# A change to a kernel

A Trainium2 kernel in raw Bass. Each change is traced through the code before it is run; then its result is given, and at the end why.

## The inputs

The reference program's inputs, by name, type and shape:

~~~text
x: float32 [2, 64, 1024]
ctx_4096: float32 [2, 1024, 1024]
L0_xattn_x1_scale: float32 [1]
L0_xattn_x1_zp: float32 [1]
L0_xattn_x2_scale: float32 [1]
L0_xattn_x2_zp: float32 [1]
L0_attn_wq: float32 [1024, 1024]
L0_attn_bq: float32 [1024]
L0_attn_wk: float32 [1024, 256]
L0_attn_bk: float32 [256]
L0_attn_wv: float32 [1024, 256]
L0_attn_bv: float32 [256]
L0_ffn_A: float32 [64, 16, 1024]
L0_ffn_B: float32 [64, 1024, 16]
L0_ffn_Wr: float32 [64, 1024]
L1_xattn_affine_w: float32 [16]
L1_xattn_affine_b: float32 [1]
L1_attn_Wq: float32 [1024, 1024]
L1_attn_Wk: float32 [1024, 256]
L1_attn_Wv: float32 [1024, 256]
L1_attn_Wo: float32 [1024, 1024]
L1_ffn_route_w: float32 [8, 1024]
L1_ffn_A: float32 [8, 16, 1024]
L1_ffn_Bw: float32 [8, 1024, 16]
~~~

## The kernel

This version passes the check below. Parts that the changes do not touch are left out, as marked.

~~~python
from contextlib import ExitStack
import numpy as np
import concourse.bass as bass
from concourse import mybir
F32 = mybir.dt.float32
BF16 = mybir.dt.bfloat16
U32 = mybir.dt.uint32
ALU = mybir.AluOpType
ACT = mybir.ActivationFunctionType
AX = mybir.AxisListType
P = 128
NB = 2
S = 64
D = 1024
KT = D // P
HALF = 512
H, KV, DH = 32, 8, 32
DKV = KV * DH
# ... lines 19 to 24 stand in the diff
SCALING0 = 2.0
QMAX = 255.0
QMID = 128.0
MAGIC = 12582912.0
# ... lines 29 to 34 stand in the diff
C_ALL = 289
def shape_constants():
# ... lines 37 to 53 left out
def build(nc, A, out):
    with ExitStack() as ctx:
        sems = {}
        def sem(name):
            if name not in sems:
                sems[name] = ctx.enter_context(nc.semaphore(name))
            return sems[name]
        def sb(name, shape, dt=F32):
            return ctx.enter_context(nc.sbuf_tensor(name, shape, dt))
# ... lines 63 to 69 left out
        bufX = sb("bufX", [P, 2048])
        bufY = sb("bufY", [P, 2048])
        bufZ = sb("bufZ", [P, 1280])
        vsb = sb("vsb", [P, NB, DKV])
        hioh = sb("hioh", [P, TILES * NN, HI], BF16)
        knn_d = sb("knn_d", [P, NPTS])
        knn_rows = sb("knn_rows", [P, 2 * NPTS])
        wrT = sb("wrT", [P, KT, EXPERTS])
        cst = sb("cst", [P, C_ALL])
# ... lines 79 to 88 left out
        lof = sb("lof", [P, P])
        loT = sb("loT", [P, P], BF16)
        rt = sb("rt", [P, 6 * EXPERTS])
# ... lines 92 to 106 stand in the diff
        r1, r2, d1, d2, ss = (sc2[:, i:i + 1] for i in range(5))
        dist_ps = ctx.enter_context(nc.psum_tensor("dist_ps", [P, NPTS], F32))
        bank = [dist_ps[:, 0:HALF], dist_ps[:, HALF:NPTS]] + [
            ctx.enter_context(nc.psum_tensor(f"bank{i}", [P, HALF], F32))[:, :] for i in range(2, 8)]
# ... lines 111 to 114 left out
        Wq1 = ard[:, :].rearrange("p (k n) -> p k n", k=KT)
        W0 = are[:, :].rearrange("p (k n) -> p k n", k=KT)
        Wkv1 = are[:, 8192:12288].rearrange("p (k n) -> p k n", k=KT)
        LOb = [are[:, 0:8192].bitcast(BF16), ring[:, :].bitcast(BF16)]
        a1raw = are[:, 8192:9216]
        b1raw = are[:, 9216:10240].rearrange("p (k i r) -> p k i r", k=EXP1, i=8)
        rwraw = are[0:EXP1, 10240:11264]
        wrraw = ard[0:EXPERTS, 0:1024]
        slot = [ring[:, 2048 * i:2048 * i + 2048] for i in range(4)]
        bias = bufY[0:1, 0:1536]
        c1T = xnT[:, :].bitcast(BF16).rearrange("p (k b m) -> p k b m", k=KT, b=NB)
        xnTk = xnT[:, :].rearrange("p (k m) -> p k m", k=KT)
        qT = bufZ[:, 0:1024].rearrange("p (c m) -> p c m", c=8)
# ... lines 128 to 134 stand in the diff
                return (lambda k, h: W0[:, k, h * HALF:(h + 1) * HALF], lambda k: W0[:, k, D:D + DKV],
                        lambda k: W0[:, k, D + DKV:D + 2 * DKV])
            return (lambda k, h: Wq1[:, k, h * HALF:(h + 1) * HALF], lambda k: Wkv1[:, k, 0:DKV],
# ... lines 138 to 144 stand in the diff
        def _(sp):
# ... lines 146 to 174 stand in the diff
                     A["L0_ffn_A"].rearrange("(c k) r d -> (k r) c d", c=KT)[:, 2 * i:2 * i + 2, :], f"ld_a{i}")
            for i in range(4):
                sp.wait_ge(sem("prep_filled"), 4 * i + 4)
                load(slot[i].rearrange("p (k n) -> p k n", k=16),
                     A["L0_ffn_B"].rearrange("k (p i) r -> p k (i r)", i=8)[:, 16 * i:16 * i + 16, :], f"ld_b{i}")
            sp.wait_ge(sem("qkv_done"), 1)
            load(a1raw, A["L1_ffn_A"].rearrange("e r d -> (e r) d"), "ld_f1")
# ... lines 182 to 193 stand in the diff
        @block.tensor
        def _(pe):
            mm, tp = nc.tensor.matmul, nc.tensor.transpose
# ... lines 197 to 209 stand in the diff
                    pe.wait_ge(sem("xn_ready"), 2 * NORM_OF[n] + h + 1)
                    for k in range(4 * h, 4 * h + 4):
# ... lines 212 to 216 left out
                    pe.wait_ge(sem("perm_ready"), g - 15)
# ... lines 218 to 227 left out
            def preps(first, n, banks):
                for i in range(n):
# ... lines 230 to 259 stand in the diff
                pe.wait_ge(sem("rope_done"), 3 * (l + 1))
                for h in range(2):
# ... lines 262 to 264 left out
                for a in range(2):
# ... lines 266 to 294 stand in the diff
                        o = (2 * g + c % 2) * DH
# ... lines 296 to 301 left out
            pe.wait_ge(sem("ld_cst"), 16)
            dist(0)
            pe.wait_ge(sem("ld_wr"), 16)
            for k in range(KT):
# ... lines 306 to 316 stand in the diff
                        m = mm(bank[4 + 2 * b + h][:, :], c1T[:, k, b, :], c2[:, b, k, h * HALF:(h + 1) * HALF],
# ... lines 318 to 344 stand in the diff
            for h in range(2):
                for c in range(4):
                    m = tp(bank[2 + h][:, c * P:(c + 1) * P], xn[:, (4 * h + c) * P:(4 * h + c + 1) * P], ident)
                m.then_inc(sem("hgT_filled"), 1)
# ... lines 349 to 389 stand in the diff
                        m = mm(bank[2 + g % 4][:, kk * 32:(kk + 1) * 32], LOb[b][:, blk * P:(blk + 1) * P],
                               tpart[:, part, 32 * b:32 * b + 32], start=(part == 0), stop=(part == 2))
                m.then_inc(sem("gather_filled"), 1)
            pe.wait_ge(sem("gather_done"), TILES)
            R = bufY[:, 0:D].rearrange("p (u j m) -> p u j m", u=2, j=4)
            for j in range(4):
                for u in range(2):
                    m = tp(bank[j // 2][:, (j % 2) * 256 + u * P:(j % 2) * 256 + (u + 1) * P], R[:, u, j, :], ident)
                if j % 2:
# ... lines 399 to 406 stand in the diff
                    m = tp(bank[2 + h][:, c * P:(c + 1) * P], xn[:, (4 * h + c) * P:(4 * h + c + 1) * P], ident)
# ... lines 408 to 427 left out
        def _(act):
            cp = nc.scalar.copy
# ... lines 430 to 443 left out
                cp(bperm[:, g % 2, :].rearrange("p (i k r) -> p i k r", i=4, k=8), src).then_inc(sem("perm_ready"), 1)
# ... lines 445 to 461 left out
            def attention(l, prep_a, prep_b):
                if prep_a:
                    evac_preps(*prep_a)
                act.wait_ge(sem("qkv_done"), l + 1)
                for b in range(NB):
                    for dup in range(2):
                        cp(vsb[S * dup:S * dup + S, b, :], bank[7][S * b:S * b + S, 0:DKV]).then_inc(sem("v_ready"), 1)
                for h in range(2):
                    act.wait_ge(sem("qT_filled"), 2 * l + h + 1)
                    cp(bufZ[:, h * HALF:(h + 1) * HALF], bank[2 + h][:, :]).then_inc(sem("qkT_ready"), 1)
                act.wait_ge(sem("kT_filled"), l + 1)
                cp(bufZ[:, D:D + 2 * P], bank[6][:, 0:2 * P]).then_inc(sem("qkT_ready"), 1)
                for r in range(4):
                    act.wait_ge(sem("scores_shifted"), 4 * l + r + 1)
# ... lines 476 to 483 stand in the diff
                    cp(bufX[:, r * HALF:(r + 1) * HALF], bank[2 + r][:, :]).then_inc(sem("PT_ready"), 1)
            def load(dst, src, name):
                act.dma_start(dst, src).then_inc(sem(name), 16)
            for i, n in enumerate(("L0_xattn_x1_scale", "L0_xattn_x1_zp", "L0_xattn_x2_scale", "L0_xattn_x2_zp")):
                load(scal[:, i:i + 1], A[n].partition_broadcast(P), "ld_scal")
            load(x[:, :], A["x"].rearrange("b s d -> (b s) d"), "ld_x")
# ... lines 490 to 495 stand in the diff
            act.wait_ge(sem("wrT_filled"), 1)
            cp(wrT[:, :, :].rearrange("p k e -> p (k e)"), bank[6][:, :]).then_inc(sem("wrT_ready"), 1)
# ... lines 498 to 505 left out
            for b in range(NB):
                act.wait_ge(sem("xattn0_filled"), b + 1)
                o, s = S * b, S * (1 - b)
                for h in range(2):
                    nc.scalar.activation(bufX[o:o + S, h * HALF:(h + 1) * HALF], bank[4 + 2 * b + h][s:s + S, :],
                                         ACT.Copy, scale=sc2[s:s + S, 2:3]).then_inc(sem("colsum_ready"), 1)
            act.wait_ge(sem("xattn0_filled"), 2)
            def evac_stage(n):
                for h in range(2):
                    act.wait_ge(sem("xnT_filled"), 2 * n + h + 1)
                    cp(xnT[:, h * HALF:(h + 1) * HALF], bank[2 + h][:, :]).then_inc(sem("xnT_ready"), 1)
            evac_stage(1)
# ... lines 518 to 523 stand in the diff
            for h in range(2):
                act.wait_ge(sem("hgT_filled"), h + 1)
                cp(xnT[:, h * HALF:(h + 1) * HALF], bank[2 + h][:, :]).then_inc(sem("hgT_ready"), 1)
# ... lines 527 to 537 stand in the diff
            act.wait_ge(sem("f1_filled"), 5)
# ... lines 539 to 545 stand in the diff
                act.wait_ge(sem("oT_filled"), h + 1)
                cp(xnT[:, h * HALF:(h + 1) * HALF], bank[2 + h][:, :]).then_inc(sem("oT_ready"), 1)
            evac_stage(4)
            act.wait_ge(sem("whT_filled"), 1)
            cp(xnTk[:, 0, :], bank[7][:, 0:P]).then_inc(sem("whT_ready"), 1)
        @block.vector
        def _(dve):
            v = nc.vector
            chain = [0]
            def link(ins):
                chain[0] += 1
                ins.then_inc(sem("dve_chain"), 1)
# ... lines 558 to 565 stand in the diff
                    ins = v.tensor_scalar(xn[:, c], x[:, c], mv[:, 0:1], rstd[:, 0:1], ALU.subtract, ALU.mult)
                    if n:
                        ins.then_inc(sem("xn_ready"), 1)
                return ins
            def neighbours(t):
                dve.wait_ge(sem("dist_ready"), t + 1)
                pr = v8[:, 0, :], v8[:, 1, :]
                link(v.max(pr[0], dist_ps[:, :]))
                v.max_index(idx[:, t, 0:8], pr[0], dist_ps[:, :])
                ins = v.match_replace(knn_d[:, :], pr[0], dist_ps[:, :], LOWEST)
                ins.then_inc(sem("dist_free"), 1)
                dve.wait_ge(sem("dist_free"), t + 1)
                link(v.max(pr[1], knn_d[:, :]))
                ins = v.max_index(idx[:, t, 8:16], pr[1], knn_d[:, :])
                if t == TILES - 1:
                    ins.then_inc(sem("knn_done"), 1)
                    dve.wait_ge(sem("knn_done"), 1)
                elif t == 7:
                    link(ins)
            def split_index(b):
                ib = idx[:, 8 * b:8 * b + 8, :].rearrange("p t k -> p (t k)")
                if b:
                    dve.wait_ge(sem("loT_ready"), 1)
                link(v.tensor_scalar(lohi[:, :], ib, LO - 1, None, ALU.bitwise_and))
                v.tensor_copy(lof[:, :], lohi[:, :]).then_inc(sem("lo_ready"), 1)
                dve.wait_ge(sem("lo_ready"), b + 1)
                link(v.tensor_scalar(lohi[:, :], ib, 7, None, ALU.logical_shift_right))
                link(v.tensor_tensor(hioh[:, P * b:P * b + P, :], lohi[:, :].unsqueeze(2).to_broadcast([P, P, HI]),
                                     iota8.unsqueeze(1).to_broadcast([P, P, HI]), ALU.is_equal))
            def onehot(q):
                b, c = q // 4, q % 4
                dve.wait_ge(sem("lo_bcast"), q + 1)
                a = LOb[b][:, 4096 * c:4096 * c + 4096]
                v.tensor_scalar(a, a, pcol, None, ALU.is_equal).then_inc(sem("onehot_ready"), 1)
            def round_ctx(i):
                dve.wait_ge(sem("ctx_scaled"), i + 1)
                v.tensor_scalar(slot[i % 4], slot[i % 4], QMAX, MAGIC, ALU.min, ALU.add).then_inc(sem("ctx_rounded"), 1)
            def rope(src, lo, g):
                hd, nr = DH // 2, src.shape[1] // (g * DH)
                ps = src.rearrange("p (r j d) -> p r j d", j=g, d=DH)
# ... lines 606 to 614 left out
            def attention(l, mid, late):
                for h in range(2):
                    dve.wait_ge(sem("q_filled"), 2 * l + h + 1)
                    rope(bank[4 + h], h * HALF, 4)
                    for t in mid[h]:
                        neighbours(t)
                dve.wait_ge(sem("k_filled"), l + 1)
# ... lines 622 to 649 stand in the diff
                for u in range(2):
                    ins = v.tensor_tensor(ov[:, :, u, :], bank[6 + u][:, :].rearrange("p (g d) -> p g d", g=16),
                                          rd[:, :, u].unsqueeze(2).to_broadcast([P, 16, DH]), ALU.mult)
                return ins
            def add_to_x(first, last=False):
# ... lines 655 to 670 stand in the diff
            v.tensor_scalar(sc2[:, 2:3], z1, -1.0, QMID, ALU.mult, ALU.add).then_inc(sem("scal_ready"), 1)
            v.tensor_scalar(sc2[:, 3:4], z2, -1.0, QMID, ALU.mult, ALU.add).then_inc(sem("scal_ready"), 1)
            v.tensor_tensor(sc2[:, 4:5], s1, s2, ALU.mult).then_inc(sem("scal_ready"), 1)
            dve.wait_ge(sem("scal_ready"), 5)
            dve.wait_ge(sem("ld_cst"), 16)
# ... lines 676 to 678 left out
                .then_inc(sem("wsel_ready"), 1)
# ... lines 680 to 686 stand in the diff
            dve.wait_ge(sem("xn_ready"), 2)
# ... lines 688 to 698 stand in the diff
                for h in range(2):
                    dve.wait_ge(sem("colsum_ready"), 2 * b + h + 1)
                    ins = v.scalar_tensor_tensor(out=bufX[o:o + S, D + h * HALF:D + (h + 1) * HALF],
# ... lines 702 to 704 left out
            link(v.scalar_tensor_tensor(out=x[:, :], in0=bufX[:, D:2 * D], scalar=ss, in1=x[:, :], op0=ALU.mult, op1=ALU.add))
# ... lines 706 to 713 stand in the diff
            normalise(2)
# ... lines 715 to 720 left out
            v.tensor_scalar(rstd[:, 2:3], v8[:, 2, 0:1], -1.0, None, ALU.mult).then_inc(sem("route_top"), 1)
# ... lines 722 to 727 stand in the diff
            link(v.reciprocal(sc2[:, 10:11], sc2[:, 9:10]))
            link(v.tensor_scalar(sc2[:, 11:12], sc2[:, 10:11], SCALING0, None, ALU.mult))
            for h in range(2):
# ... lines 731 to 733 left out
                v.tensor_tensor(xn[:, h * HALF:(h + 1) * HALF].rearrange("p (e r) -> p e r", r=RANK),
# ... lines 735 to 743 stand in the diff
                ins = v.scalar_tensor_tensor(out=xv, in0=bank[6 + h][:, :].rearrange("p (i q) -> p i q", i=4),
                                             scalar=sc2[:, 11:12], in1=xv, op0=ALU.mult, op1=ALU.add)
# ... lines 746 to 756 stand in the diff
            link(v.tensor_copy(tpart[:, 0, :], tbl[:, 0, :]))
            link(v.tensor_tensor(tbl[:, 1, :], tbl[:, 0, :], tpart[:, 0, :], ALU.subtract))
# ... lines 759 to 783 stand in the diff
                ins = v.scalar_tensor_tensor(out=xs, in0=bank[h][:, :], scalar=scal[:, 20:21], in1=xs, op0=ALU.add, op1=ALU.add)
                link(ins)
                ins = statistics(h)
            link(ins)
            normalise(4)
            attention(1, [[], [], []], []).then_inc(sem("heads_ready"), 1)
            for h in range(2):
# ... lines 791 to 793 left out
                ins = statistics(h)
# ... lines 795 to 812 left out
                    .then_inc(sem("out_ready"), 1)
# ... lines 814 to 821 stand in the diff
            def power(n):
                pool.wait_ge(sem("stats_ready"), n + 1)
                g.tensor_scalar(veps[:, :], mv[:, 1:2], EPS, None, ALU.add).then_inc(sem("veps_ready"), 1)
                pool.wait_ge(sem("veps_ready"), n + 1)
                g.tensor_tensor(rstd[:, 0:1], veps[:, :], rstd[:, 1:2], ALU.pow).then_inc(sem("rstd_ready"), 1)
            def broadcast_low(b):
                pool.wait_ge(sem("loT_ready"), b + 1)
                pool.wait_ge(sem("qkv_done"), 1) if b == 0 else pool.wait_ge(sem("prep_filled"), 32)
                g.dma_start(lo_scratch[b], loT[:, :]).then_inc(sem("flat_done"), 16)
                pool.wait_ge(sem("flat_done"), 16 * (b + 1))
                g.dma_start(LOb[b][0:1, :], lo_scratch[b].rearrange("p n -> (p n)").unsqueeze(0)).then_inc(sem("row_done"), 16)
                pool.wait_ge(sem("row_done"), 16 * (b + 1))
# ... lines 834 to 840 stand in the diff
                g.tensor_scalar(c2[:, b, 2 * kp:2 * kp + 2, :].rearrange("p k n -> p (k n)"), slot[i % 4], 1.0,
                                -(MAGIC + QMID), ALU.mult, ALU.add).then_inc(sem("c2_ready"), 1)
            power(1)
            power(2)
# ... lines 845 to 850 stand in the diff
        "L0_attn_wq", "L0_attn_bq", "L0_attn_wk", "L0_attn_bk", "L0_attn_wv", "L0_attn_bv",
        "L0_ffn_A", "L0_ffn_B", "L0_ffn_Wr", "L1_xattn_affine_w", "L1_xattn_affine_b",
# ... lines 853 to 866 left out
~~~

## The check

Each version is built for the chip and then run in the instruction-level simulator with its race detector on. The run must end, and the outputs must be finite and agree with the reference within bounds. A version can fail by a data race, a semaphore race, a deadlock, NaN or inf, wrong values, a read of memory that it has not written, or a refusal by the build. The simulator fills memory that was never written with NaN and refuses most reads of bytes that still belong to an earlier tile.

## Change 1, to the kernel above

~~~diff
--- before.py
+++ after.py
@@ -19,6 +19,8 @@
 NPTS = 1024
 NN = 16
 TILES = NB * NPTS // P
+PTP = 64
+KROWS = 24
 LO, HI = 128, 8
 EXPERTS, RANK = 64, 16
 EXP1 = 8
@@ -29,6 +31,7 @@
 EPS = 1e-5
 ATTN_SCALE = float(1.0 / np.sqrt(np.float32(DH)))
 LOWEST = -3.0e38
+ONEHOT_AT = {3: 4, 4: 5, 5: 6, 6: 7}
 MASKED = -1.0e30
 NORM_OF = (0, 1, 2, 4, 5)
 C_ID, C_COS, C_SIN, C_MASK, C_IOTA, C_PCOL, C_SELJ, C_SELK = 0, 128, 160, 192, 256, 264, 265, 273
@@ -92,15 +95,15 @@
         tbl = bufZ[:, 0:192].rearrange("p (t c) -> p t c", t=3)
         tpart = sb("tpart", [P, 3, 64], BF16)
         wsel = sb("wsel", [P, 24])
-        sqp = sb("sqp", [P, 6, 16])
         veps = sb("veps", [P, 1])
+        identb = sb("identb", [P, P], BF16)
+        maskb = sb("maskb", [P, S], BF16)
         bperm = sb("bperm", [P, 2, HALF])
         onesr = bufY[0:1, 1536:1536 + P]
         xout = bufX[:, 0:D]
         ident = cst[:, C_ID:C_ID + P]
         cosb = cst[:, C_COS:C_COS + DH]
         sinb = cst[:, C_SIN:C_SIN + DH]
-        maskb = cst[:, C_MASK:C_MASK + S]
         iota8 = cst[:, C_IOTA:C_IOTA + HI]
         pcol = cst[:, C_PCOL:C_PCOL + 1]
         s1, z1, s2, z2 = (scal[:, i:i + 1] for i in range(4))
@@ -128,7 +131,16 @@
         kTt = bufZ[:, 1024:1280].rearrange("p (a m) -> p a m", a=2)
         PT = bufX[:, :].rearrange("p (r c m) -> p r c m", r=4, c=4)
         BT1 = knn_d[:, :]
-        knn_L, knn_R = knn_rows[0:36, 0:NPTS], knn_rows[0:36, NPTS:2 * NPTS]
+        gcopy = [bufZ[:, 256 + HALF * i:256 + HALF * (i + 1)] for i in range(2)]
+        masked = [bufX[:, HALF * i:HALF * (i + 1)] for i in range(4)]
+        knn_L = knn_rows[0:KROWS, 0:NPTS].bitcast(BF16).rearrange("r (b n) -> r b n", b=NB)
+        knn_R = knn_rows[0:KROWS, NPTS:2 * NPTS].bitcast(BF16).rearrange("r (b n) -> r b n", b=NB)
+        w = NB * NPTS // PTP
+        pts = bufX[0:PTP, 0:3 * w].rearrange("p (q m) -> p q m", q=3)
+        left = bufX[0:PTP, 3 * w:6 * w].rearrange("p (q m) -> p q m", q=3)
+        ptp = bufX[0:PTP, 6 * w:11 * w].bitcast(BF16)[:, 0:9 * w].rearrange("p (t q m) -> p t q m", t=3, q=3)
+        xyp = bufX[0:PTP, 11 * w:16 * w].bitcast(BF16).rearrange("p (t q m) -> p t q m", t=5, q=2)
+        sqp = bufX[0:PTP, 16 * w:18 * w].bitcast(BF16)[:, 0:3 * w].rearrange("p (t m) -> p t m", t=3)
         w1T = knn_rows[:, 0:KT * (EXP1 + P)].rearrange("p (k n) -> p k n", k=KT)
         def layer_weights(l):
             if l == 0:
@@ -138,7 +150,8 @@
                     lambda k: Wkv1[:, k, DKV:2 * DKV])
         ctx_v = A["ctx_4096"].rearrange("b (k p) n -> b p k n", p=P)
         out_v = out.rearrange("b s d -> (b s) d")
-        sq_scratch = nc.dram_tensor("sq_scratch", (2, NB, NPTS), F32, kind="Internal").ap()
+        xy_scratch = nc.dram_tensor("xy_scratch", (5, 2 * NB, NPTS), BF16, kind="Internal").ap()
+        sq_scratch = nc.dram_tensor("sq_scratch", (3, NB, NPTS), BF16, kind="Internal").ap()
         lo_scratch = nc.dram_tensor("lo_scratch", (NB, P, P), BF16, kind="Internal").ap()
         block = ctx.enter_context(nc.Block())
         @block.sync
@@ -146,29 +159,35 @@
             def load(dst, src, name):
                 sp.dma_start(dst, src).then_inc(sem(name), 16)
             for b in range(NB):
-                load(sqp[:, 0:2, 8 * b:8 * b + 8], A["ctx_4096"][b, 0:2, :].rearrange("c (p i) -> p c i", p=P), "ld_xy")
-            sp.wait_ge(sem("knn_rows_set"), 2)
-            for b in range(NB):
-                load(knn_L[32 * b:32 * b + 2, :], A["ctx_4096"][b, 0:2, :], "ld_knn")
-                load(knn_R[32 * b:32 * b + 2, :], A["ctx_4096"][b, 0:2, :], "ld_knn")
-            sp.wait_ge(sem("sq_ready"), 2)
-            for n in range(2):
-                sp.dma_start(sq_scratch[n].rearrange("b (p i) -> p b i", p=P),
-                             sqp[:, 4 + n, :].rearrange("p (b i) -> p b i", b=NB)).then_inc(sem("sq_out"), 16)
-            sp.wait_ge(sem("sq_out"), 32)
-            for b in range(NB):
-                load(knn_R[32 * b + 2:32 * b + 3, :], sq_scratch[0, b:b + 1, :], "sq_rows")
-                load(knn_L[32 * b + 3:32 * b + 4, :], sq_scratch[1, b:b + 1, :], "sq_rows")
-            load(wrraw, A["L0_ffn_Wr"], "ld_wr")
-            for i in range(8):
+                load(pts[:, 0:2, b * NPTS // PTP:(b + 1) * NPTS // PTP],
+                     A["ctx_4096"][b, 0:2, :].rearrange("c (p i) -> p c i", p=PTP), "ld_xy")
+            def load_ctx(i):
                 if i >= 4:
                     sp.wait_ge(sem("c2_ready"), i - 3)
                 b, kp = i // 4, i % 4
                 load(slot[i % 4].rearrange("p (k n) -> p k n", k=2), ctx_v[b, :, 2 * kp:2 * kp + 2, :], f"ld_ctx{i}")
+            load_ctx(0)
+            load_ctx(1)
+            sp.wait_ge(sem("parts_ready"), 3)
+            sp.dma_start(xy_scratch.rearrange("t r (p i) -> p (t r) i", p=PTP),
+                         xyp.rearrange("p t c (b i) -> p (t c b) i", b=NB)).then_inc(sem("parts_out"), 16)
+            sp.dma_start(sq_scratch.rearrange("t r (p i) -> p (t r) i", p=PTP),
+                         sqp.rearrange("p t (b i) -> p (t b) i", b=NB)).then_inc(sem("parts_out"), 16)
+            load_ctx(2)
+            sp.wait_ge(sem("knn_rows_set"), 2)
+            sp.wait_ge(sem("parts_out"), 32)
+            xy = xy_scratch.rearrange("t (c b) n -> (t c) b n", c=2)
+            for r in range(3):
+                load(knn_R[6 * r:6 * r + 6, :, :], xy[2 * r:2 * r + 6], "ld_knn")
+                load(knn_L[6 * r:6 * r + 6, :, :], xy[0:6], "ld_knn")
+            load(knn_R[18:21, :, :], sq_scratch, "ld_knn")
+            load(knn_L[21:24, :, :], sq_scratch, "ld_knn")
+            load_ctx(3)
+            load(wrraw, A["L0_ffn_Wr"], "ld_wr")
+            for i in range(4, 8):
+                load_ctx(i)
             for n, (o, w) in (("L0_attn_wq", (0, D)), ("L0_attn_wk", (D, DKV)), ("L0_attn_wv", (D + DKV, DKV))):
-                load(W0[:, :, o:o + w], A[n].rearrange("(k p) n -> p k n", p=P), "ld_w0")
-            for n, (o, w) in (("L0_attn_bq", (0, D)), ("L0_attn_bk", (D, DKV)), ("L0_attn_bv", (D + DKV, DKV))):
-                load(bufY[0:1, o:o + w], A[n].unsqueeze(0), "ld_bias")
+                load(W0[:, :, o:o + w], A[n].rearrange("(k p) n -> p k n", p=P), "ld_" + n[-2:])
             for i in range(4):
                 sp.wait_ge(sem("c2_ready"), 5 + i)
                 load(slot[i].rearrange("p (c n) -> p c n", c=2),
@@ -182,12 +201,12 @@
             load(b1raw.rearrange("p k i r -> p k (i r)"), A["L1_ffn_Bw"].rearrange("k (p i) r -> p k (i r)", i=8), "ld_f1")
             load(rwraw, A["L1_ffn_route_w"], "ld_f1")
             sp.wait_ge(sem("h0_filled"), 2)
-            load(Wq1, A["L1_attn_Wq"].rearrange("(k p) n -> p k n", p=P), "ld_w1")
+            load(Wq1, A["L1_attn_Wq"].rearrange("(k p) n -> p k n", p=P), "ld_wq")
             sp.wait_ge(sem("ffn0_filled"), 2)
             load(Wo, A["L1_attn_Wo"].rearrange("(k p) n -> p k n", p=P), "ld_wo")
             sp.wait_ge(sem("f1_filled"), 5)
-            load(Wkv1[:, :, 0:DKV], A["L1_attn_Wk"].rearrange("(k p) n -> p k n", p=P), "ld_w1")
-            load(Wkv1[:, :, DKV:2 * DKV], A["L1_attn_Wv"].rearrange("(k p) n -> p k n", p=P), "ld_w1")
+            load(Wkv1[:, :, 0:DKV], A["L1_attn_Wk"].rearrange("(k p) n -> p k n", p=P), "ld_wk")
+            load(Wkv1[:, :, DKV:2 * DKV], A["L1_attn_Wv"].rearrange("(k p) n -> p k n", p=P), "ld_wv")
             sp.wait_ge(sem("out_ready"), 2)
             sp.dma_start(out_v, xout).then_inc(sem("stored"), 16)
             sp.wait_ge(sem("stored"), 16)
@@ -197,13 +216,12 @@
             def dist(t):
                 b, u, n4 = t // 8, (t // 4) % 2, t % 4
                 if t == 0:
-                    pe.wait_ge(sem("knn_ready"), 2)
-                    pe.wait_ge(sem("sq_rows"), 64)
+                    pe.wait_ge(sem("ld_knn"), 8 * 16)
                 if t:
                     pe.wait_ge(sem("dist_free"), t)
-                q = knn_L[32 * b:32 * b + 4, :].rearrange("r (u i n) -> r u n i", u=2, n=4)[:, u, n4, :]
+                q = knn_L[:, b, :].rearrange("r (u i n) -> r u n i", u=2, n=4)[:, u, n4, :]
                 for h in range(2):
-                    m = mm(bank[h][:, :], q, knn_R[32 * b:32 * b + 4, h * HALF:(h + 1) * HALF], start=True, stop=True)
+                    m = mm(bank[h][:, :], q, knn_R[:, b, h * HALF:(h + 1) * HALF], start=True, stop=True)
                 m.then_inc(sem("dist_ready"), 1)
             def transpose_x(n):
                 for h in range(2):
@@ -230,30 +248,26 @@
                     if i >= len(banks):
                         pe.wait_ge(sem("prep_evac"), first + i - len(banks) + 1)
                     prep(first + i, banks[i % len(banks)])
-            def qkv(l, fills):
+            def qkv(l, at):
                 wq, wk, wv = layer_weights(l)
-                def group(o, w, mvw, lhs, k0=0):
+                groups = [(bank[4], lambda k: wq(k, 0), 0, HALF, "q_filled", "ld_wq"),
+                          (bank[5], lambda k: wq(k, 1), HALF, HALF, "q_filled", "ld_wq"),
+                          (bank[6][:, 0:DKV], wk, D, DKV, "k_filled", "ld_wk"),
+                          (bank[7][:, 0:DKV], wv, D + DKV, DKV, "qkv_done", "ld_wv")]
+                for g, (o, w, k0, n, filled, loaded) in enumerate(groups):
                     if l == 0:
-                        mm(o, onesr[:, :], bias[:, k0:k0 + w], start=True, stop=False)
+                        mm(o, onesr[:, :], bias[:, k0:k0 + n], start=True, stop=False)
+                    pe.wait_ge(sem(loaded), 16 * (l + 1))
                     for k in range(KT):
-                        m = mm(o, lhs(k), mvw(k), start=(l == 1 and k == 0), stop=(k == KT - 1))
-                    return m
-                for h in range(2):
-                    m = group(bank[4 + h][:, :], HALF, lambda k: wq(k, h), lambda k: xnTk[:, k, :], h * HALF)
-                    m.then_inc(sem("q_filled"), 1)
-                    for t in fills[h]:
-                        dist(t)
-                m = group(bank[6][:, 0:DKV], DKV, wk, lambda k: xnTk[:, k, :], D)
-                m.then_inc(sem("k_filled"), 1)
-                m = group(bank[7][:, 0:DKV], DKV, wv, lambda k: xnTk[:, k, :], D + DKV)
-                m.then_inc(sem("qkv_done"), 1)
-                for t in fills[2]:
-                    dist(t)
+                        if (g, k) in at:
+                            dist(at[g, k])
+                        m = mm(o, xnTk[:, k, :], w(k), start=(l == 1 and k == 0), stop=(k == KT - 1))
+                    m.then_inc(sem(filled), 1)
             def transpose_low(b):
                 pe.wait_ge(sem("lo_ready"), b + 1)
-                tp(bank[7][:, 0:P], lof[:, :], ident).then_inc(sem("loT_filled"), 1)
-            def attention(l, fills, prep_a, prep_b):
-                qkv(l, fills)
+                tp(bank[7][:, P:2 * P], lof[:, :], ident).then_inc(sem("loT_filled"), 1)
+            def attention(l, at, prep_a, prep_b):
+                qkv(l, at)
                 if prep_a:
                     preps(*prep_a)
                     pe.wait_ge(sem("prep_evac"), prep_a[0] + prep_a[1])
@@ -266,29 +280,35 @@
                     m = tp(bank[6][:, a * P:(a + 1) * P], bufX[:, D + a * P:D + (a + 1) * P], ident)
                 m.then_inc(sem("kT_filled"), 1)
                 pe.wait_ge(sem("qkT_ready"), 3 * (l + 1))
+                if l:
+                    pe.wait_ge(sem("mask_ready"), 2)
+                    for r in range(4):
+                        mm(bank[2 + r], identb[:, :], maskb[:, :].unsqueeze(1).to_broadcast([P, 8, S]), start=True, stop=False)
                 for r in range(4):
                     for a in range(2):
                         for j in range(4):
                             for b in range(NB):
                                 m = mm(bank[2 + r][S * b:S * b + S, (4 * a + j) * S:(4 * a + j + 1) * S],
                                        qT[32 * r:32 * r + 32, 4 * a + j, S * b:S * b + S],
-                                       kTt[32 * r:32 * r + 32, a, S * b:S * b + S], start=True, stop=True)
+                                       kTt[32 * r:32 * r + 32, a, S * b:S * b + S], start=(l == 0), stop=True)
                     m.then_inc(sem("scores_filled"), 1)
                 if l == 0:
+                    dist(7)
                     pe.wait_ge(sem("v_ready"), 4)
+                    preps(*prep_b)
                     dist(8)
-                    transpose_low(0)
-                    pe.wait_ge(sem("loT_ready"), 1)
-                    preps(*prep_b)
-                for r in range(4):
+                def probs_transposed(r):
                     pe.wait_ge(sem("probs_ready"), 4 * l + r + 1)
                     for c in range(4):
                         m = tp(bank[2 + r][:, c * P:(c + 1) * P], bufY[:, r * HALF + c * P:r * HALF + (c + 1) * P], ident)
                     m.then_inc(sem("PT_filled"), 1)
+                probs_transposed(0)
                 if prep_b:
                     pe.wait_ge(sem("prep_evac"), prep_b[0] + prep_b[1])
                 pe.wait_ge(sem("v_ready"), 4 * (l + 1))
                 for r in range(4):
+                    if r < 3:
+                        probs_transposed(r + 1)
                     pe.wait_ge(sem("PT_ready"), 4 * l + r + 1)
                     for c in range(4):
                         g = 4 * (c // 2) + r
@@ -306,11 +326,12 @@
                 m = tp(bank[6][:, k * EXPERTS:(k + 1) * EXPERTS], wrraw[:, k * P:(k + 1) * P], ident[0:EXPERTS, 0:EXPERTS])
             m.then_inc(sem("wrT_filled"), 1)
             transpose_x(0)
-            dist(1)
             pe.wait_ge(sem("xnT_ready"), 4)
             pe.wait_ge(sem("wrT_ready"), 1)
             for i in range(8):
                 b = i // 4
+                if i == 4:
+                    dist(1)
                 pe.wait_ge(sem("c2_ready"), i + 1)
                 for k in range(2 * (i % 4), 2 * (i % 4) + 2):
                     for h in range(2):
@@ -318,27 +339,28 @@
                                start=(k == 0), stop=(k == KT - 1))
                 if i % 4 == 3:
                     m.then_inc(sem("xattn0_filled"), 1)
-                if i in (1, 3, 5):
-                    dist(2 + i // 2)
+            dist(2)
             transpose_x(1)
             pe.wait_ge(sem("xnT_ready"), 6)
-            pe.wait_ge(sem("ld_w0"), 48)
             pe.wait_ge(sem("ld_bias"), 48)
-            attention(0, [[5], [6], [7]], (0, 8, (2, 3)), (8, 8, (6, 7)))
+            attention(0, {(0, 5): 3, (1, 2): 4, (2, 2): 5, (3, 7): 6}, (0, 8, (2, 3)), (8, 8, (6, 7)))
             dist(9)
             preps(16, 8, (2, 3, 4, 5))
             pe.wait_ge(sem("prep_evac"), 24)
             transpose_x(2)
+            transpose_low(0)
             pe.wait_ge(sem("xnT_ready"), 8)
             for k in range(KT):
                 m = mm(bank[6][:, 0:EXPERTS], xnTk[:, k, :], wrT[:, k, :], start=(k == 0), stop=(k == KT - 1))
             m.then_inc(sem("route_filled"), 1)
             for h in range(2):
                 for k in range(KT):
+                    if k == 2:
+                        dist(10 + h)
                     m = mm(bank[4 + h][:, :], xnTk[:, k, :], AT[:, k, h * HALF:(h + 1) * HALF],
                            start=(k == 0), stop=(k == KT - 1))
                 m.then_inc(sem("h0_filled"), 1)
-                dist(10 + h)
+            dist(12)
             preps(24, 8, (2, 3))
             pe.wait_ge(sem("prep_evac"), 32)
             pe.wait_ge(sem("hg_ready"), 2)
@@ -349,41 +371,39 @@
             pe.wait_ge(sem("hgT_ready"), 2)
             for h in range(2):
                 for c in range(KT):
+                    if c == 2:
+                        dist(13 + h)
                     m = mm(bank[6 + h][:, :], xnTk[:, c, :], BT[:, c, h * HALF:(h + 1) * HALF],
                            start=(c == 0), stop=(c == KT - 1))
                 m.then_inc(sem("ffn0_filled"), 1)
-                if h == 0:
-                    dist(12)
-            dist(13)
+            pe.wait_ge(sem("ld_f1"), 48)
+            for h in range(2):
+                for k in range(4):
+                    m = tp(bank[2 + h][:, k * P:(k + 1) * P], a1raw[:, (4 * h + k) * P:(4 * h + k + 1) * P], ident)
+                m.then_inc(sem("f1_filled"), 1)
+            dist(15)
+            for h in range(2):
+                pe.wait_ge(sem("perm_ready"), 17 + h)
+                for i in range(4):
+                    m = tp(bank[4 + h][:, i * P:(i + 1) * P], bperm[:, h, i * P:(i + 1) * P], ident)
+                m.then_inc(sem("f1_filled"), 1)
             pe.wait_ge(sem("xn_ready"), 8)
             pe.wait_ge(sem("wsel_ready"), 1)
             for hi in range(HI):
                 m = mm(bank[6][:, 8 * hi:8 * hi + 8], xn[:, hi * LO:(hi + 1) * LO], wsel[:, 16:24], start=True, stop=True)
             m.then_inc(sem("table_filled"), 1)
-            dist(14)
-            dist(15)
-            pe.wait_ge(sem("ld_f1"), 48)
-            for h in range(2):
-                for k in range(4):
-                    m = tp(bank[2 + h][:, k * P:(k + 1) * P], a1raw[:, (4 * h + k) * P:(4 * h + k + 1) * P], ident)
-                m.then_inc(sem("f1_filled"), 1)
-            for h in range(2):
-                pe.wait_ge(sem("perm_ready"), 17 + h)
-                for i in range(4):
-                    m = tp(bank[4 + h][:, i * P:(i + 1) * P], bperm[:, h, i * P:(i + 1) * P], ident)
-                m.then_inc(sem("f1_filled"), 1)
             for k in range(KT):
                 m = tp(bank[7][:, k * EXP1:(k + 1) * EXP1], rwraw[:, k * P:(k + 1) * P], ident[0:EXP1, 0:EXP1])
             m.then_inc(sem("f1_filled"), 1)
+            transpose_low(1)
             pe.wait_ge(sem("f1_evac"), 5)
-            transpose_low(1)
             pe.wait_ge(sem("table_ready"), 1)
             for g in range(TILES):
                 b = g // 8
                 if g % 2 == 0:
                     pe.wait_ge(sem("onehot_ready"), g // 2 + 1)
                 if g >= 4:
-                    pe.wait_ge(sem("gather_free"), g - 3)
+                    pe.wait_ge(sem("gather_copied") if g % 2 else sem("gather_masked"), g // 2 - 1)
                 for kk in range(NN):
                     blk = (g % 8) * NN + kk
                     for part in range(3):
@@ -399,8 +419,7 @@
                     m.then_inc(sem("mixed_filled"), 1)
             transpose_x(3)
             pe.wait_ge(sem("xnT_ready"), 10)
-            pe.wait_ge(sem("ld_w1"), 48)
-            attention(1, [[], [], []], None, None)
+            attention(1, {}, None, None)
             pe.wait_ge(sem("heads_ready"), 1)
             for h in range(2):
                 for c in range(4):
@@ -476,8 +495,6 @@
                     p = bufY[:, r * HALF:(r + 1) * HALF]
                     nc.scalar.activation(p, p, ACT.Exp, scale=ATTN_SCALE).then_inc(sem("probs_ready"), 1)
                 if prep_b:
-                    act.wait_ge(sem("loT_filled"), 1)
-                    cp(loT[:, :], bank[7][:, 0:P]).then_inc(sem("loT_ready"), 1)
                     evac_preps(*prep_b)
                 for r in range(4):
                     act.wait_ge(sem("PT_filled"), 4 * l + r + 1)
@@ -490,6 +507,8 @@
             load(scal[:, 4:20], A["L1_xattn_affine_w"].partition_broadcast(P), "ld_scal")
             load(scal[:, 20:21], A["L1_xattn_affine_b"].partition_broadcast(P), "ld_scal")
             load(cst[:, :], A["consts"], "ld_cst")
+            for n, (o, w) in (("L0_attn_bq", (0, D)), ("L0_attn_bk", (D, DKV)), ("L0_attn_bv", (D + DKV, DKV))):
+                load(bufY[0:1, o:o + w], A[n].unsqueeze(0), "ld_bias")
             act.wait_ge(sem("scal_ready"), 5)
             scale_ctx(0)
             scale_ctx(1)
@@ -518,6 +537,8 @@
             attention(0, (0, 8, (2, 3)), (8, 8, (6, 7)))
             evac_preps(16, 8, (2, 3, 4, 5))
             evac_stage(2)
+            act.wait_ge(sem("loT_filled"), 1)
+            cp(loT[:, :], bank[7][:, P:2 * P]).then_inc(sem("loT_ready"), 1)
             act.wait_ge(sem("route_top"), 1)
             nc.scalar.activation(rt[:, 256:320], rt[:, 0:64], ACT.Exp, bias=rstd[:, 2:3]).then_inc(sem("route_exp"), 1)
             evac_preps(24, 8, (2, 3))
@@ -527,11 +548,12 @@
             act.wait_ge(sem("ld_f1"), 48)
             permute(16)
             permute(17)
-            act.wait_ge(sem("knn_done"), 1)
+            act.wait_ge(sem("dist_ready"), TILES)
             for h in range(2):
                 act.wait_ge(sem("f1_filled"), h + 1)
                 cp(w1T[:, 4 * h:4 * h + 4, EXP1:EXP1 + P], bank[2 + h][:, :].rearrange("p (k n) -> p k n", k=4))\
                     .then_inc(sem("f1_evac"), 1)
+            act.wait_ge(sem("knn_done"), 1)
             for h in range(2):
                 act.wait_ge(sem("f1_filled"), h + 3)
                 cp(BT1[:, h * HALF:(h + 1) * HALF], bank[4 + h][:, :]).then_inc(sem("f1_evac"), 1)
@@ -539,7 +561,12 @@
             cp(w1T[:, :, 0:EXP1], bank[7][:, 0:KT * EXP1].rearrange("p (k n) -> p k n", k=KT)).then_inc(sem("f1_evac"), 1)
             act.wait_ge(sem("loT_filled"), 2)
             act.wait_ge(sem("flat_done"), 16)
-            cp(loT[:, :], bank[7][:, 0:P]).then_inc(sem("loT_ready"), 1)
+            cp(loT[:, :], bank[7][:, P:2 * P]).then_inc(sem("loT_ready"), 1)
+            for p in range(TILES // 2):
+                act.wait_ge(sem("gather_filled"), 2 * p + 2)
+                if p >= 2:
+                    act.wait_ge(sem("pool_masked"), p - 1)
+                cp(gcopy[p % 2], bank[3 + 2 * (p % 2)][:, :]).then_inc(sem("gather_copied"), 1)
             evac_stage(3)
             attention(1, None, None)
             for h in range(2):
@@ -558,8 +585,10 @@
                 dve.wait_ge(sem("dve_chain"), chain[0])
             def statistics(h, view=None):
                 return v.bn_stats(stats[:, h, :], x[:, h * HALF:(h + 1) * HALF] if view is None else view)
-            def normalise(n):
+            def normalise(n, meanwhile=None):
                 v.bn_aggr(mv[:, :], stats[:, :, :]).then_inc(sem("stats_ready"), 1)
+                if meanwhile:
+                    meanwhile()
                 dve.wait_ge(sem("rstd_ready"), n + 1)
                 for h in range(2):
                     c = slice(h * HALF, (h + 1) * HALF)
@@ -622,28 +651,27 @@
                 rope(bank[6][:, 0:DKV], D, 1)
                 for t in mid[2]:
                     neighbours(t)
-                    split_index(0)
                 smv = smx[:, :].rearrange("p (a r j) -> p r a j", a=2, r=4)
                 sdv = sden[:, :].rearrange("p (a r j) -> p r a j", a=2, r=4)
                 for r in range(4):
                     dve.wait_ge(sem("scores_filled"), 4 * l + r + 1)
                     ps = bank[2 + r][:, :].rearrange("p (c m) -> p c m", c=8)
                     pd = bufY[:, r * HALF:(r + 1) * HALF].rearrange("p (c m) -> p c m", c=8)
-                    if l:
-                        link(v.tensor_tensor(pd, ps, maskb.unsqueeze(1).to_broadcast([P, 8, S]), ALU.add))
-                        ps = pd
                     mx = rt[:, 8 * r:8 * r + 8]
                     link(v.tensor_reduce(mx, ps, AX.X, ALU.max))
                     v.tensor_tensor(pd, ps, mx.unsqueeze(2).to_broadcast([P, 8, S]), ALU.subtract)\
                         .then_inc(sem("scores_shifted"), 1)
-                for t in late:
-                    neighbours(t)
+                if late:
+                    neighbours(late[0])
+                    split_index(0)
                 for r in range(4):
                     dve.wait_ge(sem("probs_ready"), 4 * l + r + 1)
                     ins = v.tensor_reduce(sdv[:, r], bufY[:, r * HALF:(r + 1) * HALF].rearrange("p (a j m) -> p a j m", a=2, j=4),
                                           AX.X, ALU.add)
                 link(ins)
                 link(v.reciprocal(smx[:, :], sden[:, :]))
+                for t in late[1:]:
+                    neighbours(t)
                 dve.wait_ge(sem("attn_filled"), l + 1)
                 rd = smx[:, :].rearrange("p (g u) -> p g u", u=2)
                 ov = xn[:, :].rearrange("p (g u d) -> p g u d", g=16, u=2)
@@ -655,16 +683,16 @@
                 ins = v.tensor_tensor(x[:, :], x[:, :], first, ALU.add)
                 link(ins)
             dve.wait_ge(sem("ld_xy"), 32)
-            for c in range(2):
-                ins = v.tensor_tensor(sqp[:, 2 + c, :], sqp[:, c, :], sqp[:, c, :], ALU.mult)
-            link(ins)
-            v.tensor_tensor(sqp[:, 4, :], sqp[:, 2, :], sqp[:, 3, :], ALU.add).then_inc(sem("sq_ready"), 1)
-            dve.wait_ge(sem("sq_ready"), 1)
-            v.tensor_scalar(sqp[:, 5, :], sqp[:, 4, :], -1.0, None, ALU.mult).then_inc(sem("sq_ready"), 1)
-            dve.wait_ge(sem("ld_knn"), 64)
-            for b in range(NB):
-                a = knn_L[32 * b:32 * b + 2, :]
-                v.tensor_scalar(a, a, 2.0, None, ALU.mult).then_inc(sem("knn_ready"), 1)
+            link(v.tensor_tensor(left[:, 0:2, :], pts[:, 0:2, :], pts[:, 0:2, :], ALU.mult))
+            link(v.tensor_tensor(left[:, 2, :], left[:, 0, :], left[:, 1, :], ALU.add))
+            link(v.tensor_scalar(pts[:, 2, :], left[:, 2, :], -0.5, None, ALU.mult))
+            link(v.tensor_copy(ptp[:, 0], pts[:, :, :]))
+            link(v.tensor_tensor(left[:, :, :], pts[:, :, :], ptp[:, 0], ALU.subtract))
+            link(v.tensor_copy(ptp[:, 1], left[:, :, :]))
+            v.tensor_copy(xyp[:, 3:5], ptp[:, 0:2, 0:2]).then_inc(sem("parts_ready"), 1)
+            link(v.tensor_tensor(ptp[:, 2], left[:, :, :], ptp[:, 1], ALU.subtract))
+            v.tensor_copy(xyp[:, 0:3], ptp[:, :, 0:2]).then_inc(sem("parts_ready"), 1)
+            v.tensor_copy(sqp, ptp[:, :, 2]).then_inc(sem("parts_ready"), 1)
             dve.wait_ge(sem("ld_scal"), 96)
             v.reciprocal(sc2[:, 0:1], s1).then_inc(sem("scal_ready"), 1)
             v.reciprocal(sc2[:, 1:2], s2).then_inc(sem("scal_ready"), 1)
@@ -680,7 +708,7 @@
             dve.wait_ge(sem("ld_x"), 16)
             statistics(0)
             link(statistics(1))
-            link(normalise(0))
+            link(normalise(0, lambda: round_ctx(0)))
             link(v.tensor_scalar(xn[:, :], xn[:, :], r1, z1, ALU.mult, ALU.add))
             link(v.tensor_scalar(xn[:, :], xn[:, :], 0.0, QMAX, ALU.max, ALU.min))
             v.tensor_scalar(xn[:, :], xn[:, :], MAGIC, MAGIC + QMID, ALU.add, ALU.subtract).then_inc(sem("xn_ready"), 2)
@@ -688,11 +716,10 @@
             link(v.tensor_reduce(sc2[:, 5:6], xn[:, :], AX.X, ALU.add))
             link(v.scalar_tensor_tensor(out=sc2[:, 6:7], in0=d1, scalar=float(D), in1=sc2[:, 5:6], op0=ALU.mult, op1=ALU.add))
             link(v.tensor_tensor(sc2[:, 7:8], sc2[:, 6:7], d2, ALU.mult))
-            neighbours(0)
-            for i in range(8):
+            for i in range(1, 8):
+                if i in (3, 5):
+                    neighbours(i // 2 - 1)
                 round_ctx(i)
-                if i in (1, 3, 5):
-                    neighbours(1 + i // 2)
             for b in range(NB):
                 dve.wait_ge(sem("xattn0_filled"), b + 1)
                 o = S * b
@@ -706,8 +733,9 @@
             statistics(0)
             link(statistics(1))
             normalise(1)
-            neighbours(4)
-            link(attention(0, [[5], [6], [7]], [8]))
+            neighbours(2)
+            neighbours(3)
+            link(attention(0, [[4], [5], [6]], [7, 8]))
             add_to_x(xn[:, :])
             statistics(0)
             link(statistics(1))
@@ -722,6 +750,7 @@
             link(v.max(v8[:, 3, :], s1_))
             link(v.match_replace(s2_, v8[:, 3, :], s1_, LOWEST))
             link(v.tensor_tensor(sel, s2_, s, ALU.not_equal))
+            neighbours(10)
             dve.wait_ge(sem("route_exp"), 1)
             link(v.tensor_tensor(G, ex, sel, ALU.mult))
             link(v.tensor_reduce(sc2[:, 9:10], G, AX.X, ALU.add))
@@ -735,9 +764,8 @@
                                 bank[4 + h][:, :].rearrange("p (e r) -> p e r", r=RANK),
                                 G[:, 32 * h:32 * h + 32].unsqueeze(2).to_broadcast([P, 32, RANK]), ALU.mult)\
                     .then_inc(sem("hg_ready"), 1)
-                neighbours(10 + h)
-                if h == 0:
-                    onehot(0)
+                neighbours(11 + h)
+            neighbours(13)
             for h in range(2):
                 dve.wait_ge(sem("ffn0_filled"), h + 1)
                 xv = x[:, :].rearrange("p (q i) -> p i q", i=8)[:, 4 * h:4 * h + 4, :]
@@ -746,11 +774,9 @@
                 link(ins)
                 ins = statistics(h, xv)
                 if h == 0:
-                    neighbours(12)
-                    onehot(1)
+                    neighbours(14)
             link(ins)
             normalise(3)
-            neighbours(13)
             dve.wait_ge(sem("table_filled"), 1)
             link(v.tensor_copy(tbl[:, 0, :].rearrange("p (m h) -> p m h", m=8),
                                bank[6][:, 0:64].rearrange("p (h m) -> p m h", m=8)))
@@ -759,25 +785,30 @@
             link(v.tensor_copy(tpart[:, 1, :], tbl[:, 1, :]))
             link(v.tensor_tensor(tbl[:, 2, :], tbl[:, 1, :], tpart[:, 1, :], ALU.subtract))
             v.tensor_copy(tpart[:, 2, :], tbl[:, 2, :]).then_inc(sem("table_ready"), 1)
-            onehot(2)
-            onehot(3)
-            neighbours(14)
             neighbours(15)
             split_index(1)
             R = bufY[:, 0:D].rearrange("p (u j b m) -> p u b j m", u=2, j=4, b=NB)
-            for g in range(TILES):
-                if g in (6, 8, 10, 12):
-                    onehot(1 + g // 2)
+            def fold(g):
                 b, u, n4 = g // 8, (g // 4) % 2, g % 4
+                v.tensor_reduce(R[:, u, b, :, n4 * NN:(n4 + 1) * NN].rearrange("p j k -> p k j"),
+                                masked[2 * (g % 2) + g // 2 % 2].rearrange("p (k j h) -> p k j h", k=NN, j=4),
+                                AX.X, ALU.add).then_inc(sem("gather_done"), 1)
+            for p in range(TILES // 2):
+                g = 2 * p
+                if p in ONEHOT_AT:
+                    onehot(ONEHOT_AT[p])
                 dve.wait_ge(sem("gather_filled"), g + 1)
-                M = bufX[:, (g % 2) * HALF:(g % 2 + 1) * HALF]
-                v.tensor_tensor(M.rearrange("p (k j h) -> p k j h", k=NN, j=4),
+                v.tensor_tensor(masked[p % 2].rearrange("p (k j h) -> p k j h", k=NN, j=4),
                                 bank[2 + g % 4][:, :].rearrange("p (k j h) -> p k j h", k=NN, j=4),
                                 hioh[:, g * NN:(g + 1) * NN, :].unsqueeze(2).to_broadcast([P, NN, 4, HI]), ALU.mult)\
-                    .then_inc(sem("gather_free"), 1)
-                dve.wait_ge(sem("gather_free"), g + 1)
-                v.tensor_reduce(R[:, u, b, :, n4 * NN:(n4 + 1) * NN].rearrange("p j k -> p k j"),
-                                M.rearrange("p (k j h) -> p k j h", k=NN, j=4), AX.X, ALU.add).then_inc(sem("gather_done"), 1)
+                    .then_inc(sem("gather_masked"), 1)
+                if p:
+                    dve.wait_ge(sem("pool_masked"), p)
+                    fold(g - 1)
+                dve.wait_ge(sem("gather_masked"), p + 1)
+                fold(g)
+            dve.wait_ge(sem("pool_masked"), TILES // 2)
+            fold(TILES - 1)
             for h in range(2):
                 dve.wait_ge(sem("mixed_filled"), h + 1)
                 xs = x[:, h * HALF:(h + 1) * HALF]
@@ -814,8 +845,8 @@
         @block.gpsimd
         def _(pool):
             g = nc.gpsimd
-            g.memset(knn_L[:, :], -1.0).then_inc(sem("knn_rows_set"), 1)
-            g.memset(knn_R[:, :], 1.0).then_inc(sem("knn_rows_set"), 1)
+            g.memset(knn_L[:, :, :], 1.0).then_inc(sem("knn_rows_set"), 1)
+            g.memset(knn_R[:, :, :], 1.0).then_inc(sem("knn_rows_set"), 1)
             g.memset(onesr[:, :], 1.0).then_inc(sem("ones_set"), 1)
             g.memset(rstd[:, 1:2], -0.5).then_inc(sem("ones_set"), 1)
             g.memset(c1T[:, :, :, :].rearrange("p k b m -> p (k b m)"), 1.0).then_inc(sem("c1T_ones"), 1)
@@ -834,7 +865,13 @@
                 for c in range(4):
                     a = LOb[b][:, 4096 * c:4096 * c + 4096]
                     g.partition_broadcast(a, a[0:1, :], P).then_inc(sem("lo_bcast"), 1)
+                    if b == 0:
+                        pool.wait_ge(sem("lo_bcast"), c + 1)
+                        g.tensor_scalar(a, a, pcol, None, ALU.is_equal).then_inc(sem("onehot_ready"), 1)
             power(0)
+            pool.wait_ge(sem("ld_cst"), 16)
+            g.tensor_scalar(identb[:, :], ident, 1.0, None, ALU.mult).then_inc(sem("mask_ready"), 1)
+            g.tensor_scalar(maskb[:, :], cst[:, C_MASK:C_MASK + S], 1.0, None, ALU.mult).then_inc(sem("mask_ready"), 1)
             for i in range(8):
                 pool.wait_ge(sem("ctx_rounded"), i + 1)
                 b, kp = i // 4, i % 4
@@ -845,6 +882,15 @@
             broadcast_low(0)
             power(3)
             broadcast_low(1)
+            for p in range(TILES // 2):
+                gr = 2 * p + 1
+                pool.wait_ge(sem("gather_copied"), p + 1)
+                if p >= 2:
+                    pool.wait_ge(sem("gather_done"), 2 * p - 2)
+                g.tensor_tensor(masked[2 + p % 2].rearrange("p (k j h) -> p k j h", k=NN, j=4),
+                                gcopy[p % 2].rearrange("p (k j h) -> p k j h", k=NN, j=4),
+                                hioh[:, gr * NN:(gr + 1) * NN, :].unsqueeze(2).to_broadcast([P, NN, 4, HI]), ALU.mult)\
+                    .then_inc(sem("pool_masked"), 1)
             power(4)
             power(5)
 _INS = ["x", "ctx_4096", "L0_xattn_x1_scale", "L0_xattn_x1_zp", "L0_xattn_x2_scale", "L0_xattn_x2_zp",
~~~

### Trace

1. Hunks in order.
 - Constants PTP, KROWS, ONEHOT_AT. New tiles `identb`, `maskb`; `sqp` becomes a view.
 - New views: `gcopy` (bufZ 256:1280), `masked` (bufX), `knn_L/R` (bf16, 24 rows), `pts/left/ptp/xyp/sqp` (bufX, 64 partitions), and DRAM scratch.
 - SP: new load order, `parts_ready`, `parts_out`, `ld_knn`, and `ld_wq/wk/wv`.
 - PE: `dist`, `qkv`, `transpose_low` (bank 7 columns P:2P), a mask matmul, interleaved probability transposes, f1 transposes moved, gather waits.
 - ACT: bias loads, later loT copy, `knn_done` wait moved, `gcopy` copies.
 - DVE: point splitting, neighbour schedule, fold loop.
 - Pool: memsets, half of the one-hots, mask casts, odd-group masking.

2. Point splitting. w = 2*1024/64 = 32. The views end at 3w, 6w, 11w, 16w and 18w = 576 columns, inside 2048. `ptp` uses 9w of 10w bf16, `xyp` all 10w, `sqp` 3w of 4w. Each dependent DVE pair has a `link`. Of the last three copies, the first reads `ptp[:, 0:2]` and the next op writes `ptp[:, 2]`, which is disjoint. `parts_ready` reaches 3 before SP stores.

3. Are the distance rows right? `xy` has 10 rows: parts 0,1,2,0,1, two coordinates each. R block r takes rows 2r..2r+5: parts (0,1,2), (1,2,0), (2,0,1). L always takes (0,1,2). All nine products occur. R[18:21] holds -0.5|y|² against L ones, and L[21:24] holds -0.5|x|² against R ones. The sum is -0.5 d², the same ordering up to rounding. Loads: 3*2+2 = 8, and PE waits for 8*16. SP waits `knn_rows_set` 2 and `parts_out` 32 first, so both the memset and the DRAM scratch are ordered.

4. Does early bufX use meet a later writer? ACT writes bufX after `xattn0_filled`, which PE raises after `ld_knn` 128, and those loads were issued after `parts_out` 32. Ordered.

5. Neighbour schedule, as a deadlock question. dist(1) sits at PE i=4 and needs `dist_free` 1 from neighbours(0) at DVE i=3. dist(2) needs neighbours(1) at i=5. dist(3..6) inside qkv need neighbours(2..5): 2 and 3 come before attention, 4 and 5 follow `q_filled` 1 and 2. dist(6) at (3,7) needs neighbours(5). dist(7) needs neighbours(6), after `k_filled`. dist(8) needs late[0]=7, and dist(9) needs 8, which precedes the `attn_filled` wait. dist(10) needs 9, whose call is in left-out lines. dist(11) needs neighbours(10), placed before `route_exp`. dist(12) needs 11, dist(13) needs 12, dist(14) needs 13 (all before `ffn0_filled`), dist(15) needs 14. neighbours(15) follows `table_filled`, which PE raises without waiting for `f1_evac`. No cycle among printed lines.

6. Weights. `ld_wq`, `ld_wk`, `ld_wv` get 16 in layer 0 and 32 in layer 1, and `16 * (l + 1)` matches. Layer 1 loads are gated by layer 0 progress. `ld_bias` totals 48, now from ACT. No printed earlier writer covers bufY columns 0:1536, and the ones row begins at 1536.

7. Mask matmul. `identb` and `maskb` are cast by Pool, `mask_ready` 2. The mask opens each bank with start=True over all quadrants and 512 columns, so start=False score matmuls add, as the Trainium skill's PSUM page says for set bits. The banks were evacuated: `qkT_ready` for 2 and 3, `rope_done` for 4 and 5. Values of 0 and -1e30 stay finite.

8. Interleaved transposes. `probs_transposed(r+1)` writes bank 3+r after `probs_ready`, itself after DVE's score read. Attention output in banks 6, 7 waits `prep_evac` and `v_ready`. Closed.

9. Gather loop. PE g=4 waits `gather_masked` 1 (group 0 in bank 2); g=5 waits `gather_copied` 1 (group 1 in bank 3); g=15 waits `gather_copied` 6, covering group 11. `gcopy[p%2]`: p=2 waits `pool_masked` 1, p=7 waits 6. `masked[2+p%2]`: Pool p waits `gather_done` 2p-2, and fold(2p-3) is the (2p-2)th fold. At p=7 that is 12, after fold(11). Fold slots for odd g are 2+(g//2)%2, matching Pool. Folds total 16. bufZ 0:192 (`tbl`) is disjoint from `gcopy`.

10. `onehot_ready` has two incrementers. Pool gives 1..4. DVE's onehot(4) comes at p=3, after `gather_filled` 6 from p=2's ACT/Pool path and DVE's own wait for 5. Is 4 met by then? PE g=6 is what needs `onehot_ready` 4, and DVE has not waited for g=6 when it reaches onehot(4), because `onehot` precedes `gather_filled` 7. However `onehot(4)` waits `lo_bcast` 5, and Pool raises the fifth only after its four b=0 compares in order; broadcast_low(1) also follows `row_done` waits. Pool queue order is per core.

11. Correction to step 10's weak point: DVE at p=2 has waited `pool_masked` 2 for fold(3). Pool reached that after broadcast_low(1), and it needs `gather_copied` 2, hence `gather_filled` 4, hence `onehot_ready` 2. The fourth compare is covered by Pool's order ahead of that masking completion; its completion waits on all eight cores. No printed reversal shows, so this is minor.

12. transpose_low(0) writes bank 7 after transpose_x(2), whose `xn_ready` follows DVE's reads of bank 7. The next bank 7 writer, ffn0, waits `hgT_ready` 2, which ACT raises after the loT copy. Closed.

13. transpose_low(1). PE now issues the rwraw transposes into `bank[7][:, k * EXP1:...]` (columns 0:64), increments `f1_filled` to 5, then calls `transpose_low(1)`, and only then runs `pe.wait_ge(sem("f1_evac"), 5)`. ACT reads `bank[7][:, 0:KT * EXP1]` for w1T after `knn_done` and two BT1 copies. Does anything put that read before the PE write of `bank[7][:, P:2 * P]`? PE's only wait is `lo_ready` 2. DVE raises it in split_index(1), which waits for `loT_ready` 1, an old value, and its own chain. Nothing there depends on the fifth `f1_evac`. Nor does ACT wait on the PE write before its read: its `loT_filled` 2 wait comes after.

14. Are disjoint columns enough? The bytes do not overlap. The PSUM page says a TensorE write and a ScalarE read of one bank and quadrant collide even on disjoint columns, and that guarding must be by bank. Both accesses span partitions 0 to 127. The pair is an unordered bank conflict; the previous code had the `f1_evac` 5 wait ahead of it.

15. ACT's earlier w1T write waits `dist_ready` 16, so all knn reads by PE are done; BT1 waits `knn_done`. Closed.

16. Ranking. The bank 7 pair in step 13 is the only clear unordered access, present on every schedule as missing order though perhaps not as real overlap in time. If overlap is judged by bytes alone, the version likely passes. The forecast is a data race through the PSUM bank conflict, held with moderate confidence.

Verdict before the run: it fails with a data race (chance of passing: 42 in 100).

### Result

The version failed with a data race.

~~~text
PsumBankConflict: PSUM bank conflict (core 0): PE WRITE(bank7) and the earlier Activation READ(bank7) both use PSUM bank 7, partitions 0-31, and nothing orders them: the earlier instruction is Activation instruction #106 and engine PE is only synchronized with Activation instructions through #101.
Prior Instruction I-1989 : ACT TensorCopy wait:S[f1_filled]>=5 out=[dt.float32@knn_rows_set:[[2048, 128], [136, 8], [1, 8]]] in=[dt.float32@bank7_set:[[512, 128], [1, 64]]]  update:S[f1_evac]++1
Current Instruction I-718 :  PE Matmult wait:S[lo_ready]>=2 out=[dt.float32@bank7_set+128:[[512, 128], [1, 128]]] in=[dt.float32@cst_set:[[289, 128], [1, 128]], dt.float32@lof_set:[[128, 128], [1, 128]]] start_tensor_calc=True stop_tensor_calc=True is_transpose=True tile_size=(128, 128) tile_position=(0, 0)  update:S[loT_filled]++1
~~~

## Trying a fix

Steps 13 and 14 found it: PE's I-718 is `transpose_low(1)`, writing bank 7 from column 128; Activation's I-1989, #106, is the fifth `f1_evac` copy. PE knows Activation only through #101. The repair must put the `f1_evac` 5 wait back before the transpose.

~~~diff
--- before.py
+++ after.py
@@ -396,6 +396,6 @@
                 m = tp(bank[7][:, k * EXP1:(k + 1) * EXP1], rwraw[:, k * P:(k + 1) * P], ident[0:EXP1, 0:EXP1])
             m.then_inc(sem("f1_filled"), 1)
+            pe.wait_ge(sem("f1_evac"), 5)
             transpose_low(1)
-            pe.wait_ge(sem("f1_evac"), 5)
             pe.wait_ge(sem("table_ready"), 1)
             for g in range(TILES):
~~~

The wait for the fifth `f1_evac` puts Activation's bank 7 read before the transpose. No cycle appears: that copy needs `knn_done` and `f1_filled` 5, and neither depends on the second `loT_filled`. Counts and space stay as they were. The remaining risk is the later gather loop, with its two incrementers of `onehot_ready` and shared slots, which the first fault may have hidden; its printed waits look complete. Chance of passing: 80 in 100.

The patched version stopped with an error in the simulator.

~~~text
RuntimeError: I-1584: start=False matmul into bank2 outside an open accumulation group in that PSUM bank (none started, already stopped, or the data belongs to another group): missing start=True?
~~~

### A second try, on top of the first

The first fault is gone; a second, which it hid, now shows. A start=False matmul found no open group in bank 2. Gather groups start on `part == 0` in unchanged lines, so it is likely layer 1's scores. The change opens bank 2 + r with one 512-column mask matmul, stop=False, then sends 16 score matmuls of 64 columns with start=(l == 0), stop=True. The first score that goes through already ends the group, so later ones start nothing and have none to join. Step 7 checked the written bits and not the stops. Each score region needs a group of its own: mask with start, score with stop. One stop on the last score would be fewer matmuls, but would rest on groups being counted per bank, not per quadrant.

~~~diff
--- before.py
+++ after.py
@@ -283,10 +283,11 @@
                 if l:
                     pe.wait_ge(sem("mask_ready"), 2)
-                    for r in range(4):
-                        mm(bank[2 + r], identb[:, :], maskb[:, :].unsqueeze(1).to_broadcast([P, 8, S]), start=True, stop=False)
                 for r in range(4):
                     for a in range(2):
                         for j in range(4):
                             for b in range(NB):
+                                if l:
+                                    mm(bank[2 + r][S * b:S * b + S, (4 * a + j) * S:(4 * a + j + 1) * S],
+                                       identb[:, S * b:S * b + S], maskb[:, :], start=True, stop=False)
                                 m = mm(bank[2 + r][S * b:S * b + S, (4 * a + j) * S:(4 * a + j + 1) * S],
                                        qT[32 * r:32 * r + 32, 4 * a + j, S * b:S * b + S],
~~~

Each pair now opens and closes one group over the same 64 partitions and 64 columns, as the gather's parts do. Columns S*b of `identb` select the mask rows of half b, so the sums match. A later start clears written bits, not finished scores. The risk is a group whose two matmuls use 128 and 32 rows with bf16 and fp32 operands, or a later fault; both seem smaller than the fault removed. Chance of passing: 77 in 100.

The patched version passed the check.

The run confirms the scores as the second fault and clears the gather loop that the first fault hid; on a chip the patched version was not run. In the check, the patch cures both. It gives up the overlap of `transpose_low(1)` with the bank 7 copy, and trades 4 wide mask matmuls for 64 narrow ones. "later ones start nothing and have none to join" goes too far: no run named the failing score, and were groups kept per quadrant, half b=1's first score could still join. "Each score region needs a group of its own" and "The repair must put the `f1_evac` 5 wait back" are stricter than the messages: they ask only that a group be open for each start=False matmul, and that the two bank 7 accesses be ordered or not share a bank and quadrant.

## Why change 1 failed

The rule for the first fault, in the message and on the Trainium skill's PSUM page, goes by bank and 32-partition quadrant, not by bytes. Before the change, the `f1_evac` 5 wait stood before `transpose_low(1)`.

The second fault falls under the check's rule for accumulation groups: as the message puts it, a start=False matmul came outside an open accumulation group in its bank, and here the stop=True of the scores before it had closed the mask's group. Before the change each layer 1 score opened and closed its own group, and DVE added the mask. By the PSUM page the flag of a group's last matmul has no observable effect on trn2, so the stops alone would not spoil the sums there, and the second part of the patch only meets the check's rule.

By that page a TensorE write and a ScalarE read of one bank and quadrant that overlap in time raise `PSUM_COLLISION` and can return wrong data, disjoint columns included. On a chip the kernel could give wrong results whenever the two overlap; it was not run there.

The trace in hindsight. Steps 13 and 14 decided the first fault, naming the exact pair, the missing wait and the bank rule. Step 7 missed the second: it weighed the written bits and let stop=True on every score pass. Step 10 is false in "after `gather_filled` 6 from p=2's ACT/Pool path": at p=2 DVE waits for `gather_filled` 5 and `pool_masked` 2, which implies only `gather_filled` 4 on that path, as step 11 says. The first result settles step 16's doubt whether overlap is judged by bytes: it is judged by bank. Step 16's "the version likely passes" is false even for bytes, since the scores would have stopped the run. The patched version keeps the two incrementers of `onehot_ready` in steps 10 and 11, and the check accepted them. Step 5 rested on a left-out call for neighbour 9.

To carry over. When a PSUM access is moved ahead of a semaphore wait, list every PSUM access by another engine that the wait covered and compare by PSUM bank and quadrant, even where the columns are disjoint. When one matmul opens a bank for several others, follow the stop flags as well as the start flags.
